# A change to a kernel

A Trainium2 kernel in raw Bass. Each change is traced through the code before it is run; then its result is given, and at the end why.

## The inputs

From the reference program:

~~~python
kernel_name = 'mk_seq_postln_d1_jaxref_r8_7190a7'
_drawn_inputs = setup_inputs
def setup_inputs(seed: int=0):
    np.random.seed(seed)
    _w = jnp.asarray
    def _L0_attn_setup():
        import jax, jax.numpy as jnp
        import numpy as np
        B, T, C, H = (2, 256, 128, 16)
        R = 32
        LORA_SCALE = 0.5
        HD = C // H
        def lora_linear(x, w, b, la, lb):
            return x @ w.T + b + LORA_SCALE * (x @ la.T @ lb.T)
        key = jax.random.key(seed)
        ks = jax.random.split(key, 8)
        std = 0.02
        return {'x': jax.random.normal(ks[0], (B, T, C), jnp.float32), 'w_attn': jax.random.normal(ks[1], (3 * C, C), jnp.float32) * std, 'b_attn': jnp.zeros((3 * C,), jnp.float32), 'la_attn': jax.random.normal(ks[2], (R, C), jnp.float32) * std, 'lb_attn': jax.random.normal(ks[3], (3 * C, R), jnp.float32) * std, 'w_proj': jax.random.normal(ks[4], (C, C), jnp.float32) * std, 'b_proj': jnp.zeros((C,), jnp.float32), 'la_proj': jax.random.normal(ks[5], (R, C), jnp.float32) * std, 'lb_proj': jax.random.normal(ks[6], (C, R), jnp.float32) * std}
    _L0_attn_in = _L0_attn_setup()
    def _L0_ffn_setup():
        import jax, jax.numpy as jnp
        import numpy as np
        NUM_EXPERTS = 8
        TOP_K = 2
        B, T, D, F = (4, 256, 128, 352)
        key = jax.random.key(seed)
        ks = jax.random.split(key, 5)
        return {'x': jax.random.normal(ks[0], (B, T, D), dtype=jnp.float32), 'router_w': jax.random.normal(ks[1], (D, NUM_EXPERTS), dtype=jnp.float32) * 0.02, 'gate_proj': jax.random.normal(ks[2], (NUM_EXPERTS, D, F), dtype=jnp.float32) * 0.02, 'up_proj': jax.random.normal(ks[3], (NUM_EXPERTS, D, F), dtype=jnp.float32) * 0.02, 'down_proj': jax.random.normal(ks[4], (NUM_EXPERTS, F, D), dtype=jnp.float32) * 0.02}
    _L0_ffn_in = _L0_ffn_setup()
    _d = {'L0_attn_x': _L0_attn_in['x'], 'L0_attn_w_attn': _L0_attn_in['w_attn'], 'L0_attn_b_attn': _L0_attn_in['b_attn'], 'L0_attn_la_attn': _L0_attn_in['la_attn'], 'L0_attn_lb_attn': _L0_attn_in['lb_attn'], 'L0_attn_w_proj': _L0_attn_in['w_proj'], 'L0_attn_b_proj': _L0_attn_in['b_proj'], 'L0_attn_la_proj': _L0_attn_in['la_proj'], 'L0_attn_lb_proj': _L0_attn_in['lb_proj'], 'L0_ffn_router_w': _L0_ffn_in['router_w'], 'L0_ffn_gate_proj': _L0_ffn_in['gate_proj'], 'L0_ffn_up_proj': _L0_ffn_in['up_proj'], 'L0_ffn_down_proj': _L0_ffn_in['down_proj']}
    _x0 = _d['L0_attn_x']
    _d['L0_attn_x'] = jax.random.normal(jax.random.fold_in(jax.random.key(seed), 1), (4, 512, 128), dtype=_x0.dtype)
    del _x0
    return _d
def setup_inputs(seed=0):
    import zlib
    import numpy as np
    out = dict(_drawn_inputs(seed))
    spreads = {'L0_attn_b_attn': (0.0, 0.398), 'L0_attn_b_proj': (0.0, 0.1)}
    factors = {'L0_attn_w_attn': 8.0,
     'L0_attn_la_attn': 8.0,
     'L0_attn_lb_attn': 8.0,
     'L0_attn_la_proj': 8.0,
     'L0_attn_lb_proj': 8.0,
     'L0_ffn_router_w': 8.0,
     'L0_ffn_gate_proj': 8.0,
     'L0_ffn_up_proj': 8.0,
     'L0_ffn_down_proj': 8.0}
    for name, (base, spread) in spreads.items():
        noise = np.random.default_rng([zlib.crc32(name.encode()), seed]).standard_normal(out[name].shape)
        drawn = base * np.exp(spread * noise) if base else spread * noise
        out[name] = jnp.asarray(drawn.astype(out[name].dtype))
    for name, factor in factors.items():
        out[name] = (out[name] * factor).astype(out[name].dtype)
    return out
~~~

## The kernel

This version passes the check below. Parts that the changes do not touch are left out, as marked.

~~~python
from contextlib import ExitStack
import math
import concourse.bass as bass
from concourse import mybir
ALU = mybir.AluOpType
ACT = mybir.ActivationFunctionType
F32 = mybir.dt.float32
BF16 = mybir.dt.bfloat16
I32 = mybir.dt.int32
U32 = mybir.dt.uint32
AX_X = mybir.AxisListType.X
P = 128
# ... lines 13 to 18 left out
):
    B, T, C = x.shape
    H = 16
    D = C // H
    LORA_R = la_attn.shape[0]
    LORA_SCALE = 0.5
    SCALE = float(D) ** -0.5
    EPS = 1e-5
    NEG = -3.0e38
    E = router_w.shape[1]
# ... lines 29 to 31 left out
    TB = T // P
    HQ = 4
    QPB = H // HQ
# ... lines 35 to 45 stand in the diff
    MAX_TILES = TOKENS // P
    ET = (2 * TOKENS + E * (P - 1)) // P
    def sure_tiles(batches):
        return -(-(2 * batches * T - E * (P - 1)) // P)
    TILES_FROM = (0, sure_tiles(B - 2), sure_tiles(B - 1), ET)
    PHASES = len(TILES_FROM) - 1
    ROW = C + 2
    NO_ROW = 1 << 20
    ONE_ONE = 0x3F803F80
# ... lines 55 to 61 stand in the diff
    with ExitStack() as ctx:
# ... lines 63 to 66 left out
        def sem(name):
            return ctx.enter_context(nc.semaphore(name))
# ... lines 69 to 82 left out
        before = sb("before", [P, P], BF16)
# ... lines 84 to 87 left out
        ones_rows = sb("ones_rows", [PARTS, QPB * 2 * T], BF16)
# ... lines 89 to 110 left out
        Qs = sb("Qs", [P, G, 2, T], BF16)
        Ks = sb("Ks", [P, G, 2, T], BF16)
# ... lines 113 to 181 left out
        parts = [early_parts[:, 0], early_parts[:, 1], late_parts[:, 0], late_parts[:, 1]]
# ... lines 183 to 194 left out
        ys = take(OUT_RING * C).rearrange("p (n c) -> p n c", n=OUT_RING)
        back = Qs[:, :, :, :].rearrange("p g c t -> p (g c t)").bitcast(F32)[:, 0:2 * B * TB * C].rearrange("p (b j t c) -> p b j t c", b=B, j=2, t=TB)
        slot = [pb(f"slot{i}", [P, 2 * T]) for i in range(3)]
        pvo = pb("pvo", [P, T])
        misc = pb("misc", [P, T])
        miscb = misc[:, :].bitcast(BF16)
        def bank(b):
            return misc[:, :] if b < B - 1 else slot[2][:, T:2 * T]
# ... lines 203 to 209 stand in the diff
        qk_out, v_out = sem("qk_out"), sem("v_out")
# ... lines 211 to 216 stand in the diff
        mT_full, mT_copied = sem("mT_full"), sem("mT_copied")
# ... lines 218 to 227 left out
        router_full, scores_copied, hot_ready, gap_ready, egap_ready = sem("router_full"), sem("scores_copied"), sem("hot_ready"), sem("gap_ready"), sem("egap_ready")
# ... lines 229 to 236 left out
        xg_loaded = [sem(f"xg_loaded{i}") for i in range(RING)]
# ... lines 238 to 240 left out
        y_scattered = [sem(f"y_scattered{i}") for i in range(RING)]
        back_loaded = [sem(f"back_loaded{i}") for i in range(B)]
        first_added, shift_ready, norm2, last_half, out_stored = sem("first_added"), sem("shift_ready"), sem("norm2"), sem("last_half"), sem("out_stored")
        S_UNITS = [(3, 0, 2), (3, 2, 2), (2, 0, 2), (2, 2, 2), (1, 0, 4), (0, 0, 4)]
        T_UNITS = [(0, 0, 2), (0, 2, 2), (1, 0, 2), (1, 2, 2), (2, 0, 4), (3, 0, 4)]
        NU = len(S_UNITS)
        MASKED_FROM = G - 2
# ... lines 248 to 251 left out
        def s_view(u, n):
            qb, _, heads = S_UNITS[u]
            return slot[n][:, :].rearrange("p (a c k) -> p a c k", a=2, k=[128, 256, 512, 512][qb])[:, :, 0:heads // 2, 0:(qb + 1) * P]
        def t_view(u, n):
            kb, _, heads = T_UNITS[u]
            return slot[n][:, :].rearrange("p (a c k) -> p a c k", a=2, k=[512, 512, 256, 128][kb])[:, :, 0:heads // 2, 0:PW[kb]]
        def p_view(par, kb):
            return Pt[:, par, POFF[kb]:POFF[kb] + HQ * PW[kb]].rearrange("p (h q) -> p h q", h=HQ)
# ... lines 260 to 273 stand in the diff
        def expert_steps(eng, step):
            for s in range(LOOP_FROM):
                step(s, s % RING)
            with eng.Fori(0, (LOOP_ENDS - LOOP_FROM) // RING) as i:
                for r in range(RING):
                    step(RING * i + (LOOP_FROM + r), (LOOP_FROM + r) % RING)
            for s in range(LOOP_ENDS, ET + 2):
                step(s, s % RING)
        block = ctx.enter_context(nc.Block())
        @block.sync
        def _(sp):
# ... lines 285 to 287 left out
            sp.dma_start(LA[:, 0, :], la_attn).then_inc(la_loaded, 16)
# ... lines 289 to 294 stand in the diff
                stack_rows(sp, b, s, 1)
                sp.wait_ge(low_out[s], b + 1)
                stack_rows(sp, b, s, 2)
# ... lines 298 to 306 stand in the diff
                    sp.dma_start(GUW[:, e, w, :], src[e]).then_inc(experts_loaded, 16)
                full = F // P
# ... lines 309 to 321 stand in the diff
                store_maxrows(g)
            for g in range(4, 6):
                load_parts(3, g - 4)
                store_maxrows(g)
            sp.wait_ge(v_out, B)
            sp.wait_ge(stacks_loaded[2], 16 * STACK_DMAS)
            for g in range(6, G):
                store_maxrows(g)
                if g == 6 + E // 2:
                    sp.wait_ge(stacks_loaded[3], 16 * STACK_DMAS)
# ... lines 332 to 335 left out
            def load_rows(j):
                ring = j % RING
                at = first_row(j)
                if j >= RING:
                    sp.wait_ge(y_scattered[ring], 16 * (j // RING))
                sp.dma_start(xg[:, ring, :], rows_scratch[bass.ds(at, P), :]).then_inc(xg_loaded[ring], 16)
# ... lines 342 to 345 left out
            for j in range(TILES_FROM[1]):
# ... lines 347 to 356 stand in the diff
            sp.wait_ge(tables_ready[2], 1)
            sp.wait_ge(scattered[B - 1], 2 * TB * 16)
            sp.wait_ge(filled, 16 * E)
            for j in range(TILES_FROM[2], ET):
                load_rows(j)
            for r in range(RING):
                sp.wait_ge(y_scattered[r], 16 * len(range(r, ET, RING)))
# ... lines 364 to 373 left out
        def _(pool):
# ... lines 375 to 382 left out
            pool.affine_select(out=middle, in_=middle, compare_op=ALU.not_equal, fill=1.0,
                               base=0, pattern=[[-1, HALF]], channel_multiplier=1).then_inc(ident0, 1)
            pool.wait_ge(ident0, 4)
            pool.affine_select(out=middle, in_=middle, compare_op=ALU.not_equal, fill=1.0,
                               base=-HALF, pattern=[[-1, HALF]], channel_multiplier=1).then_inc(consts_ready, 1)
            upper = tri[0:HALF, :]
# ... lines 389 to 394 left out
            upper = tri_after[0:HALF, :]
            pool.affine_select(out=upper, in_=upper, compare_op=ALU.is_ge, fill=NEG,
                               base=-HALF, pattern=[[1, P]], channel_multiplier=-1).then_inc(mask_ready, 1)
            pool.memset(ones_rows[:, :].bitcast(I32), ONE_ONE).then_inc(ones_ready, 1)
# ... lines 399 to 409 stand in the diff
            pool.memset(done_tiles[:, :], 0.0)
# ... lines 411 to 426 left out
                               base=0, pattern=[[1, E], [-1, E]], channel_multiplier=0)
# ... lines 428 to 433 stand in the diff
                    last = pool.tensor_tensor(X[:, t, :], X[:, t, :], bp_rows[:, :], ALU.add)
                last.then_inc(xb_ready, 1)
            def value_bias(b):
                pool.wait_ge(values_out, b + 1)
                for t in range(TB):
                    last = pool.tensor_tensor(V9[:, QPB * b:QPB * (b + 1), t, :, 0:D],
                                              values[:, b, t * C:(t + 1) * C].rearrange("p (i h d) -> p i h d", i=QPB, h=HQ),
                                              bv_rows[:, :].rearrange("p (i h d) -> p i h d", i=QPB, h=HQ), ALU.add)
# ... lines 442 to 456 left out
            def select(g, kb):
                pool.wait_ge(exp_done, NU * g + [2, 4, 5, 6][kb])
# ... lines 459 to 474 left out
            def scatter_rows(b, n):
                j, t = n // TB, n % TB
                if n == 0:
                    pool.wait_ge(place_ready, b + 1)
                    pool.wait_ge(numbered, b + 1)
                pool.indirect_dma_start(rows_scratch, bass.IndirectOffsetOnAxis(place[:, b % 2, j, t:t + 1], 0),
                                        rows[:, b % 2, j, t, :], None).then_inc(scattered[b], 16)
# ... lines 482 to 554 left out
            def scatter_results(j, ring):
                wait_counted(ys_ready, j + 1)
                pool.indirect_dma_start(chosen_scratch, bass.IndirectOffsetOnAxis(xg[:, ring, C:C + 1].bitcast(U32), 0),
                                        ys[:, ring % OUT_RING, :], None, bounds_check=2 * TOKENS - 1,
                                        oob_is_err=False).then_inc(y_scattered[ring], 16)
# ... lines 560 to 562 left out
            for j in range(LOOP_FROM):
# ... lines 564 to 576 stand in the diff
            for j in range(ET // RING * RING, ET):
                scatter_results(j, j % RING)
# ... lines 579 to 591 left out
        def _(act):
# ... lines 593 to 600 left out
            def copy_xT(b):
# ... lines 602 to 604 left out
                act.activation(xT[:, b % 2, :], misc[:, :], ACT.Copy).then_inc(xT_out, 1)
            def copy_high(b, s, src):
                act.wait_ge((q_full, k_full)[s], b + 1)
                act.activation(parts[b][:, s, 0, :], src, ACT.Identity, bias=bqk[:, s:s + 1]).then_inc(high_out[s], 1)
# ... lines 609 to 614 left out
            copy_xT(1)
# ... lines 616 to 629 stand in the diff
            copy_high(2, 0, pvo[:, :])
            copy_high(2, 1, misc[:, :])
            copy_values(2, pvo[:, :])
            copy_xT(3)
            copy_high(3, 0, pvo[:, :])
# ... lines 635 to 637 left out
            def copy_pv(g):
# ... lines 639 to 641 left out
                act.activation(pvs[:, :], pvo[:, :], ACT.Copy).then_inc(pvs_copied, 1)
# ... lines 643 to 655 left out
            def copy_scores(b):
                act.wait_ge(router_full, b + 1)
                act.activation(sc[:, :, :].rearrange("p t e -> p (t e)"), bank(b)[:, 0:TB * E], ACT.Copy).then_inc(scores_copied, 1)
# ... lines 659 to 661 left out
            def exp(g, u):
                kb, h0, heads = T_UNITS[u]
# ... lines 664 to 693 left out
            act.wait_ge(low_out[0], 2)
            act.wait_ge(low_out[1], 2)
# ... lines 696 to 698 left out
            def silu(s, two):
                act.wait_ge(gate_full, s + 1)
                if not isinstance(s, int) or s >= 2:
                    act.wait_ge(h_ready, s - 1)
                act.activation(sg[:, two, :], slot[two][:, 0:F], ACT.Silu).then_inc(silu_done, 1)
            def weigh(j, ring, freed):
                act.wait_ge(y_full, j + 1)
                if freed is not None:
                    act.wait_ge(y_scattered[(ring - OUT_RING) % RING], freed)
                act.activation(ys[:, ring % OUT_RING, :], pvo[:, 0:C], ACT.Copy, scale=xg[:, ring, C + 1:C + 2]).then_inc(ys_ready, 1)
# ... lines 709 to 722 stand in the diff
                    if s == 4:
                        normed(B - 1)
                    if s == 5:
# ... lines 726 to 731 stand in the diff
                for t in range(TB if b < B - 1 else TB // 2):
# ... lines 733 to 736 left out
        def _(dve):
            chain = [0]
            def link(instruction):
                instruction.then_inc(dchain, 1)
# ... lines 741 to 746 stand in the diff
                              ALU.mult).then_inc(weights_out, 1)
            dve.wait_ge(weights_full, 2)
            for j in range(2):
                dve.tensor_copy(WT[:, j, :].rearrange("p (a d g) -> p a d g", a=2, d=D),
                                slot[2][:, j * C:(j + 1) * C].rearrange("p (g a d) -> p a d g", a=2, d=D))
            dve.tensor_copy(WT[:, 2, :], slot[2][:, 2 * C:3 * C]).then_inc(weights_out, 1)
            def split(b, s, out):
                high, mid, low = (parts[b][:, s, e, :] for e in range(PARTS))
                dve.wait_ge(high_out[s], b + 1)
# ... lines 756 to 762 left out
                dve.tensor_copy(mid, out).then_inc(mid_out[s], 1)
                dve.wait_ge(mid_out[s], b + 1)
                dve.tensor_tensor(low, out, mid, ALU.subtract).then_inc(low_out[s], 1)
            for b in range(2):
                for s in range(2):
                    split(b, s, rest[:, s, :])
                if b == 0:
                    dve.wait_ge(weights_full, 3)
                    dve.tensor_copy(WPT[:, :], pvo[:, 0:C]).then_inc(weights_out, 1)
            def row_max(g, u):
                qb, h0, heads = S_UNITS[u]
# ... lines 774 to 778 left out
            def normalize(g):
# ... lines 780 to 782 left out
                dve.reciprocal(rl[:, :, :], v[:, :, :, D]).then_inc(rl_ready, 1)
# ... lines 784 to 805 left out
            def choose(b):
                dve.wait_ge(scores_copied, b + 1)
                for t in range(TB):
                    last = dve.max(top[:, t, :], sc[:, t, :])
                link(last)
                for t in range(TB):
                    last = dve.max_index(topi[:, t, :], top[:, t, :], sc[:, t, :])
                dve.tensor_tensor(gap[:, :], top[:, :, 1], top[:, :, 0], ALU.subtract).then_inc(gap_ready, 1)
                link(last)
                link(dve.tensor_copy(topf[:, :, :].rearrange("p j t -> p t j"), topi[:, :, 0:2]))
                for j in range(2):
                    last = dve.tensor_tensor(hot[:, j], lanes[:, :, :],
                                             topf[:, j, :].rearrange("p (t a) -> p t a", a=1).broadcast_to([P, TB, E]), ALU.is_equal)
                link(last)
                link(dve.tensor_tensor(hots[:, :, :], hot[:, 0], hot[:, 1], ALU.add))
                with nc.allow_low_precision(reason="counts up to four are exact in bf16"):
                    dve.tensor_reduce(hot_sum[:, :], hots[:, :, :].rearrange("p t e -> p e t"), AX_X, ALU.add).then_inc(hot_ready, 1)
            def place_rows(b):
                dve.wait_ge(egap_ready, b + 1)
                link(dve.tensor_scalar(gap[:, :], egap[:, :], 1.0, None, ALU.add))
                link(dve.reciprocal(gap[:, :], gap[:, :]))
                dve.tensor_copy(rows[:, b % 2, 0, :, C + 1], gap[:, :])
                dve.tensor_tensor(rows[:, b % 2, 1, :, C + 1], gap[:, :], egap[:, :], ALU.mult)
                dve.wait_ge(prefix_full, b + 1)
                if b >= 1:
                    dve.tensor_copy(counts[:, b - 1], bank(b)[:, TB * E:TB * E + E]).then_inc(counted, 1)
                for j in range(2):
                    last = dve.tensor_tensor(ranks[:, j], hot[:, j], bank(b)[:, 0:TB * E].rearrange("p (t e) -> p t e", e=E), ALU.mult)
                last.then_inc(prefix_read, 1)
                dve.wait_ge(prefix_read, b + 1)
                link(dve.tensor_reduce(rank[:, :, :], ranks[:, :, :, :], AX_X, ALU.add))
                dve.tensor_tensor(carry[:, :], carry[:, :], hot_sum[:, :], ALU.add)
                if b >= 2:
                    dve.wait_ge(scattered[b - 2], 2 * TB * 16)
                dve.scalar_tensor_tensor(out=place[:, b % 2], in0=topf[:, :, :], scalar=float(REGION), in1=rank[:, :, :],
                                         op0=ALU.mult, op1=ALU.add).then_inc(place_ready, 1)
            def tables(p):
                first, n = TILES_FROM[p], TILES_FROM[p + 1] - TILES_FROM[p]
                ends_all = p == PHASES - 1
                past_p, pastn_p = past[:, 0:n, :], pastn[:, 0:n, :]
                expert_p, first_p, behind_p = expert_f[:, 0:n], first_f[:, 0:n], behind[:, 0:n]
                dve.wait_ge(counted, p + 1)
                link(dve.scalar_tensor_tensor(out=over[:, :, :], in0=steps16[:, :, :], scalar=0.0 if ends_all else float(P - 1),
                                              in1=counts[:, p].rearrange("p (e a) -> p e a", a=1).broadcast_to([P, E, MAX_TILES]),
                                              op0=ALU.add, op1=ALU.is_lt))
                link(dve.tensor_reduce(ntiles[:, :], over[:, :, :], AX_X, ALU.add))
                dve.tensor_tensor(to_next[:, :], ntiles[:, :], done_tiles[:, 1:E + 1], ALU.subtract)
                link(dve.tensor_tensor(left[:, :], ntiles[:, :], done_tiles[:, 0:E], ALU.subtract))
                link(dve.tensor_tensor(prod8[:, :, :], lower[:, :, :], left[:, :].rearrange("p (a e) -> p a e", a=1).broadcast_to([P, E, E]), ALU.mult))
                link(dve.tensor_reduce(ends[:, :], prod8[:, :, :], AX_X, ALU.add))
                link(dve.tensor_tensor(past_p, tile_no[:, 0:n, :], ends[:, :].rearrange("p (a e) -> p a e", a=1).broadcast_to([P, n, E]), ALU.is_ge))
                link(dve.tensor_tensor(pastn_p, past_p, to_next[:, :].rearrange("p (a e) -> p a e", a=1).broadcast_to([P, n, E]), ALU.mult))
                dve.tensor_reduce(expert_p, past_p, AX_X, ALU.add)
                link(dve.tensor_reduce(first_p, pastn_p, AX_X, ALU.add))
                link(dve.scalar_tensor_tensor(out=first_p, in0=tile_no[:, 0:n, 0], scalar=done_tiles[:, 0:1], in1=first_p,
                                              op0=ALU.add, op1=ALU.subtract))
                if ends_all:
                    link(dve.tensor_scalar(behind_p, first_p, -1.0, ntiles[:, E - 1:E], ALU.mult, ALU.add))
                    link(dve.tensor_tensor(behind_p, behind_p, past[:, 0:n, E - 1], ALU.mult))
                    link(dve.tensor_tensor(first_p, first_p, behind_p, ALU.add))
                    link(dve.tensor_scalar(expert_p, expert_p, float(E - 1), None, ALU.min))
                link(dve.tensor_scalar(first_p, first_p, float(P), None, ALU.mult))
                dve.tensor_copy(expert_of[:, first:first + n], expert_p)
                dve.scalar_tensor_tensor(out=row_of[:, first:first + n], in0=expert_p, scalar=float(REGION), in1=first_p,
                                         op0=ALU.mult, op1=ALU.add).then_inc(tables_ready[p], 1)
                if not ends_all:
                    link(dve.tensor_tensor(started[:, :], ends[:, :], left[:, :], ALU.subtract))
                    link(dve.tensor_scalar(started[:, :], started[:, :], -1.0, float(n), ALU.mult, ALU.add))
                    link(dve.scalar_tensor_tensor(out=now[:, :], in0=started[:, :], scalar=0.0, in1=left[:, :], op0=ALU.max, op1=ALU.min))
                    link(dve.tensor_tensor(done_tiles[:, 0:E], done_tiles[:, 0:E], now[:, :], ALU.add))
            def fills():
                link(dve.tensor_tensor(fill_f[:, :], counts[:, PHASES - 1], region_f[:, :], ALU.add))
                dve.tensor_copy(fill_row[:, :], fill_f[:, :]).then_inc(fills_ready, 1)
            def step(g):
                k, b, scores = g % 4, g // 4 - 1, g + 2 < G
                for u in range(NU):
# ... lines 882 to 895 left out
                    if u == 3 and g < 4:
                        if g >= 1:
                            dve.wait_ge(low_out[(g - 1) % 2], 2 + (g + 1) // 2)
# ... lines 899 to 903 left out
            for b in range(2):
                dve.wait_ge(stacks_loaded[b], 16 * STACK_DMAS)
# ... lines 906 to 910 left out
                step(g)
# ... lines 912 to 918 stand in the diff
                    dve.wait_ge(gu_full, j - 1)
                dve.tensor_copy(xgT[:, two, :], misc[:, 0:P]).then_inc(xgT_ready, 1)
            def copy_hT(j, two):
                dve.wait_ge(hT_full, j + 1)
                if not isinstance(j, int) or j >= 2:
# ... lines 924 to 931 left out
            def expert_step(s, m):
                static = isinstance(s, int)
                if not static or s + 1 < ET:
                    copy_xT(s + 1, (m + 1) % 2)
                if static and s == 0:
# ... lines 937 to 956 stand in the diff
            def shift(b):
# ... lines 958 to 977 left out
        def _(pe):
            def transpose_x(b):
                pe.wait_ge(x_loaded[b], 16)
                if b:
                    pe.wait_ge(xT_out, b)
# ... lines 983 to 995 left out
            pe.wait_ge(weights_out, 1)
# ... lines 997 to 999 left out
            def project_qk(b, s, dst):
                pe.matmul(dst, WT[:, s, :], xT[:, b % 2, :], start=True, stop=True).then_inc((q_full, k_full)[s], 1)
# ... lines 1002 to 1005 left out
            pe.wait_ge(weights_out, 2)
            pe.wait_ge(xT_out, 1)
            project_qk(0, 0, slot[0][:, 0:T])
            project_qk(0, 1, slot[0][:, T:2 * T])
            pe.wait_ge(xT_out, 2)
# ... lines 1011 to 1017 left out
            pe.matmul(pvo[:, 0:C], LA[:, 1, :], lbT[:, 3, :], start=False, stop=True, skip_group_check=True).then_inc(weights_full, 1)
            def half(tile, a):
                return tile[HALF * a:HALF * (a + 1)]
            def mask_piece(dst, rows_, piece):
                n, width = dst.shape[1], dst.shape[2]
                return dst, rows_, piece.rearrange("p (o k) -> p o k", o=1).broadcast_to([HALF, n, width])
            def scores_q(g, u):
                qb, h0, heads = S_UNITS[u]
                v = s_view(u, q_slot(g, u))
                for a in range(2):
                    dst, picked, mask = mask_piece(v[:, a, :, qb * P:(qb + 1) * P], half(pick, a)[:, HALF:3 * HALF], half(tri, a))
                    pe.matmul(dst, picked, mask, start=True, stop=False, skip_group_check=True)
                for a in range(2):
                    dst, picked, mask = mask_piece(v[:, a, :, qb * P + HALF:(qb + 1) * P], half(pick, a)[:, 0:P], half(tri, a)[:, 0:HALF])
                    pe.matmul(dst, picked, mask, start=False, stop=False, skip_group_check=True)
# ... lines 1033 to 1040 stand in the diff
                masked = g >= MASKED_FROM
                kb, h0, heads = T_UNITS[u]
                v = t_view(u, k_slot(g, u))
                if masked:
# ... lines 1045 to 1047 left out
                    for a in range(2):
                        dst, picked, mask = mask_piece(v[:, a, :, 0:HALF], half(pick, a)[:, HALF:3 * HALF], half(tri_after, a)[:, HALF:P])
                        pe.matmul(dst, picked, mask, start=False, stop=False, skip_group_check=True)
# ... lines 1051 to 1058 stand in the diff
                pe.wait_ge(mparts_ready, g + 1)
                pe.transpose(miscb[0:MAX_ROWS, 0:P], mparts[:, g % 2].rearrange("p a e c t -> p (a e c t)"), identb[:, :]).then_inc(mT_full, 1)
            def weighted_values(g, kb):
                if g >= MASKED_FROM:
                    pe.wait_ge(exp_done, NU * g + [2, 4, 5, 6][kb])
                else:
                    pe.wait_ge(selected, TB * g + kb + 1)
                if kb == 0:
                    pe.wait_ge(pvs_copied, g)
                for h in range(HQ):
                    last = pe.matmul(pvo[32 * h:32 * h + D + 1, kb * P:T], V9[:, g, kb, h, :], p_view(g % 2, kb)[:, h, :],
# ... lines 1070 to 1077 left out
            def transpose_y(b):
                pe.wait_ge(y_done, QPB * b + QPB)
# ... lines 1080 to 1087 left out
            def transpose_x1(b):
                pe.wait_ge(x1_ready, b + 1)
                for t in range(TB):
                    last = pe.transpose(bank(b)[:, t * P:(t + 1) * P], rows[:, b % 2, 0, t, 0:C], identf[:, :])
                last.then_inc(x1T_full, 1)
# ... lines 1093 to 1099 left out
            def count_before(b):
                pe.wait_ge(hot_ready, b + 1)
                pe.matmul(bank(b)[:, 0:TB * E], before[:, :], hots[:, :, :].rearrange("p t e -> p (t e)"), start=True, stop=False, skip_group_check=True)
                for t in range(TB - 1):
                    n = TB - 1 - t
                    pe.matmul(bank(b)[:, (t + 1) * E:TB * E].rearrange("p (t e) -> p t e", e=E), onesb[:, :],
                              hots[:, t:t + 1, :].broadcast_to([P, n, E]), start=False, stop=False, skip_group_check=True)
                pe.matmul(bank(b)[:, 0:TB * E].rearrange("p (t e) -> p t e", e=E), onesb[:, :],
                          carry[:, :].rearrange("p (a e) -> p a e", a=1).broadcast_to([P, TB, E]), start=False, stop=False, skip_group_check=True)
                pe.matmul(bank(b)[:, TB * E:TB * E + E], onesb[:, :], carry[:, :], start=False, stop=False, skip_group_check=True)
                pe.matmul(bank(b)[:, TB * E:TB * E + E], onesb[:, :], hot_sum[:, :], start=False, stop=True,
                          skip_group_check=True).then_inc(prefix_full, 1)
            def step(g):
# ... lines 1113 to 1165 left out
                if g >= 1:
                    pe.wait_ge(mT_copied, g + 2)
                    if k == 2 and ended:
                        pe.wait_ge(scores_copied, b + 1)
# ... lines 1170 to 1179 left out
            def last_step(g):
# ... lines 1181 to 1203 left out
                if k == 2:
# ... lines 1205 to 1208 left out
                    pe.wait_ge(scores_copied, b + 1)
# ... lines 1210 to 1217 left out
                slot_free(5)
# ... lines 1219 to 1225 stand in the diff
                    if n >= 3:
                        pe.wait_ge(max_done, n - 2)
                    elif n == 0:
                        pe.wait_ge(low_out[1], 1)
                    elif n == 1:
                        pe.wait_ge(values_out, 2)
                    else:
# ... lines 1233 to 1244 stand in the diff
                        transpose_x(3)
                    if n == NU:
                        pe.wait_ge(values_out, 3)
                        pe.wait_ge(xT_out, 4)
                        project_qk(3, 0, pvo[:, :])
                    if n == NU + 2:
                        transpose_max(0)
                    if n == NU + 3:
                        pe.wait_ge(qk_out, 3)
                        project_qk(3, 1, pvo[:, :])
# ... lines 1255 to 1266 stand in the diff
                if g == 4:
# ... lines 1268 to 1271 left out
            def transpose_rows(j, ring):
                if isinstance(j, int):
                    pe.wait_ge(xg_loaded[ring], 16 * (j // RING + 1))
                else:
                    pe.wait_ge(xg_loaded[ring], 16 * ((j - ring) // RING + 1))
                if not isinstance(j, int) or j >= 1:
                    pe.wait_ge(xgT_ready, j)
                pe.transpose(misc[:, 0:P], xg[:, ring, 0:C], identf[:, :]).then_inc(xgT_full, 1)
# ... lines 1280 to 1304 left out
            def expert_step(s, m):
                static = isinstance(s, int)
                if static and s + 1 == TILES_FROM[1]:
                    pe.wait_ge(tables_ready[1], 1)
                if (s == 0 or s == LOOP_ENDS) if static else m == LOOP_FROM % RING:
                    experts.clear()
                    experts[m] = expert_number(s)
                if not static or s + 1 < ET:
                    transpose_rows(s + 1, (m + 1) % RING)
                if not static or s < ET:
                    gate_up(s, m % 2, experts[m])
                if static:
                    if s == 0:
# ... lines 1318 to 1323 stand in the diff
                if not static or 1 <= s <= ET:
                    transpose_hidden(s - 1, (m - 1) % 2)
                if not static or s >= 2:
                    if (m - 2) % RING not in experts:
                        experts[(m - 2) % RING] = expert_number(s - 2)
                    down(s - 2, m % 2, experts[(m - 2) % RING])
                if static:
# ... lines 1331 to 1342 stand in the diff
            weighted_values(G - 1, 1)
# ... lines 1344 to 1373 left out
~~~

## The check

Each version is built for the chip and then run in the instruction-level simulator with its race detector on. The run must end, and the outputs must be finite and agree with the reference within bounds. A version can fail by a data race, a semaphore race, a deadlock, NaN or inf, wrong values, a read of memory that it has not written, or a refusal by the build. The simulator fills memory that was never written with NaN and refuses most reads of bytes that still belong to an earlier tile. The race detector takes semaphore waits and drains, with what follows from them, as order. Queue order serves between TensorE's matmuls and transposes, except in the row-tile case below; on another engine it does not order a compute instruction's write after an earlier compute instruction's read, whatever the distance. It also counts as data races, when nothing orders them, two engines on one PSUM bank and 32-partition quadrant, reads included; two matmuls from different row tiles of one tiling mode into one bank and quadrant; and two Pool instructions in which different Q7 cores both read or both write the same 16 partitions, the cores being counted from each operand's start partition. A wait on an engine's compute instruction covers its earlier compute instructions. Most reads of SBUF or PSUM bytes last written under another tensor's name are refused, padding included.

## Change 1, to the kernel above

~~~diff
--- before.py
+++ after.py
@@ -35,11 +35,10 @@
     G = B * QPB
     PARTS = 3
     PRODUCTS = 6
-    ROWS = D * PRODUCTS
-    ALL_ROWS = ROWS + PARTS
     Q_PARTS = (0, 0, 0, 1, 1, 2)
     K_PARTS = (0, 1, 2, 0, 1, 0)
     HALF = P // 2
+    BLOCK = HALF // D
     FC = [(c, min(P, F - c)) for c in range(0, F, P)]
     NFC = len(FC)
     REGION = TOKENS + 2 * P
@@ -55,7 +54,7 @@
     RING = 8
     OUT_RING = 4
     POOL_ADDS = (1, 2, 3)
-    assert (T, C, TB, QPB) == (512, P, 4, 4) and PARTS + D * PRODUCTS <= HALF
+    assert (T, C, TB, QPB) == (512, P, 4, 4) and PRODUCTS < BLOCK and PARTS <= D
     x_tiles = x.rearrange("b (t p) c -> p (b t) c", p=P)
     out_tiles = out.rearrange("b (t p) c -> p (b t) c", p=P)
     chosen = chosen_scratch.rearrange("(j t p) c -> j p t c", j=2, p=P)
@@ -203,7 +202,8 @@
         lb_loaded, w_loaded, la_loaded, late_loaded, bqk_loaded = sem("lb_loaded"), sem("w_loaded"), sem("la_loaded"), sem("late_loaded"), sem("bqk_loaded")
         x_loaded = [sem(f"x_loaded{b}") for b in range(B)]
         consts_ready, ident_ready, ident0, mask_ready = sem("consts_ready"), sem("ident_ready"), sem("ident0"), sem("mask_ready")
-        ones_ready, ones_loaded, masks_loaded = sem("ones_ready"), sem("ones_loaded"), sem("masks_loaded")
+        ones_ready, masks_loaded = sem("ones_ready"), sem("masks_loaded")
+        ones_loaded = [sem(f"ones_loaded{b}") for b in range(B)]
         weights_full, weights_out = sem("weights_full"), sem("weights_out")
         xT_full, xT_out = sem("xT_full"), sem("xT_out")
         q_full, k_full, v_full = sem("q_full"), sem("k_full"), sem("v_full")
@@ -211,6 +211,7 @@
         split_rest, values_out = sem("split_rest"), sem("values_out")
         high_out, mid_out, low_out = ([sem(f"{part}_out{s}") for s in range(2)] for part in ("high", "mid", "low"))
         stacks_loaded = [sem(f"stacks_loaded{b}") for b in range(B)]
+        cleared = [sem(f"cleared{b}") for b in range(B)]
         scores_for_max, max_done = sem("scores_for_max"), sem("max_done")
         scores_for_exp, exp_done = sem("scores_for_exp"), sem("exp_done")
         mchain, mparts_ready = sem("mchain"), sem("mparts_ready")
@@ -260,14 +261,18 @@
         def number_column(b, j):
             return rows[:, b % 2, j, :, C:C + 1].rearrange("p t a -> p (t a)").bitcast(I32)
         LATE_DMAS = 4
-        STACK_DMAS = 2 * 2 * PRODUCTS
+        STACK_DMAS = 2 * PRODUCTS
         def stack_rows(eng, b, s, part):
             for e in range(PRODUCTS):
                 if (Q_PARTS, K_PARTS)[s][e] == part:
-                    for a in range(2):
-                        row = HALF * a + D * e
-                        eng.dma_start((Qs, Ks)[s][row:row + D, QPB * b:QPB * (b + 1)].rearrange("p g c t -> p (g c t)"),
-                                      parts[b][HALF * a:HALF * (a + 1), s, part, :]).then_inc(stacks_loaded[b], 16)
+                    eng.dma_start((Qs, Ks)[s][e:P:BLOCK, QPB * b:QPB * (b + 1)].rearrange("p g c t -> p (g c t)"),
+                                  parts[b][:, s, part, :]).then_inc(stacks_loaded[b], 16)
+        def free_rows(a):
+            return slice(HALF * a + PRODUCTS, HALF * a + PRODUCTS + BLOCK * PARTS, BLOCK)
+        def clear_stacks(eng, b):
+            for stack in (Qs, Ks):
+                last = eng.memset(stack[:, QPB * b:QPB * (b + 1)].rearrange("p g c t -> p (g c t)").bitcast(I32), 0)
+            last.then_inc(cleared[b], 1)
         LOOP_FROM = 16
         assert TILES_FROM[1] < LOOP_FROM <= TILES_FROM[2]
         LOOP_ENDS = LOOP_FROM + (ET - 1 - LOOP_FROM) // RING * RING
@@ -289,6 +294,7 @@
             for b in range(1, B):
                 sp.dma_start(X[:, b * TB:(b + 1) * TB, :], x_tiles[:, b * TB:(b + 1) * TB, :]).then_inc(x_loaded[b], 16)
             def load_parts(b, s):
+                sp.wait_ge(cleared[b], 1)
                 sp.wait_ge(high_out[s], b + 1)
                 stack_rows(sp, b, s, 0)
                 sp.wait_ge(mid_out[s], b + 1)
@@ -298,9 +304,8 @@
             def store_maxrows(g):
                 sp.wait_ge(mT_copied, g + 1)
                 for a in range(2):
-                    row = HALF * a + ROWS
                     n = MAX_ROWS // 2
-                    sp.dma_start(Qs[row:row + PARTS, g].rearrange("e c (t q) -> e (c t) q", q=P),
+                    sp.dma_start(Qs[free_rows(a), g].rearrange("e c (t q) -> e (c t) q", q=P),
                                  mT[n * a:n * (a + 1), g % 2, :]).then_inc(maxrows[g % 2], 16)
             def load_expert(e):
                 for w, src in enumerate((gate_proj, up_proj)):
@@ -309,13 +314,12 @@
                 sp.dma_start(DW[:, e, 0:full, :], down_proj[e, 0:full * P, :].rearrange("(k p) c -> p k c", p=P)).then_inc(experts_loaded, 16)
                 sp.dma_start(DW[0:F - full * P, e, full, :], down_proj[e, full * P:F, :]).then_inc(experts_loaded, 16)
             load_parts(0, 0)
+            sp.wait_ge(low_out[1], 1)
+            stack_rows(sp, 0, 1, 1)
+            stack_rows(sp, 0, 1, 2)
             load_parts(1, 0)
-            sp.wait_ge(high_out[1], 2)
-            stack_rows(sp, 1, 1, 0)
+            load_parts(1, 1)
             store_maxrows(0)
-            sp.wait_ge(low_out[1], 2)
-            stack_rows(sp, 1, 1, 1)
-            stack_rows(sp, 1, 1, 2)
             store_maxrows(1)
             for g in range(2, 4):
                 load_parts(2, g - 2)
@@ -347,10 +351,12 @@
                 load_rows(j)
             sp.wait_ge(tables_ready[1], 1)
             sp.wait_ge(scattered[B - 2], 2 * TB * 16)
-            for j in range(TILES_FROM[1], TILES_FROM[2]):
+            for j in range(TILES_FROM[1], TILES_FROM[2] - E // 2):
                 load_rows(j)
             sp.wait_ge(fills_ready, 1)
             for e in range(E):
+                if e % 2 == 0:
+                    load_rows(TILES_FROM[2] - E // 2 + e // 2)
                 at = sp.value_load(fill_row[0:1, e:e + 1], min_val=e * REGION, max_val=e * REGION + TOKENS)
                 sp.dma_start(rows_scratch[bass.ds(at, 2 * P), :].rearrange("(p a) c -> p (a c)", a=2),
                              fill[:, :, :].rearrange("p a c -> p (a c)")).then_inc(filled, 16)
@@ -399,11 +405,12 @@
             pool.wait_ge(mask_ready, 2)
             for mask in (tri, tri_after):
                 pool.dma_start(mask[HALF:P, :], mask[0:HALF, :]).then_inc(masks_loaded, 16)
-            pool.wait_ge(ones_ready, 1)
-            for a in range(2):
-                row = HALF * a + ROWS
-                pool.dma_start(Ks[row:row + PARTS].rearrange("p (b g) c t -> p b (g c t)", b=B),
-                               ones_rows[:, :].rearrange("p (o t) -> p o t", o=1).broadcast_to([PARTS, B, QPB * 2 * T])).then_inc(ones_loaded, 16)
+            def load_ones(b):
+                pool.wait_ge(ones_ready, 1)
+                pool.wait_ge(cleared[b], 1)
+                for a in range(2):
+                    pool.dma_start(Ks[free_rows(a), QPB * b:QPB * (b + 1)].rearrange("p g c t -> p (g c t)"), ones_rows[:, :]).then_inc(ones_loaded[b], 16)
+            load_ones(0)
             pool.memset(carry[:, :], 0.0)
             pool.memset(minus_half[:, :], -0.5)
             pool.memset(euler[:, :], math.e)
@@ -428,6 +435,9 @@
             pool.memset(fill[:, :, :], 0.0).then_inc(ident0, 1)
             pool.wait_ge(ident0, 8)
             pool.memset(fill[:, :, C:C + 1].bitcast(I32), NO_ROW).then_inc(lists_ready, 1)
+            for b in range(1, B):
+                clear_stacks(pool, b)
+                load_ones(b)
             def add_bias(b):
                 pool.wait_ge(xT_full, b + 1)
                 for t in range(b * TB, (b + 1) * TB):
@@ -564,13 +574,13 @@
                 scatter_results(j, j % RING)
                 if j == 0:
                     inverse_deviation(B - 1)
-                if j == 2:
+                if j == 1:
                     number_rows(B - 1)
-                if j == 4:
+                if j == 3:
                     power_gap()
-                if 7 <= j < 7 + TB:
-                    scatter_rows(B - 1, 2 * (j - 7))
-                    scatter_rows(B - 1, 2 * (j - 7) + 1)
+                if 5 <= j < 5 + TB:
+                    scatter_rows(B - 1, 2 * (j - 5))
+                    scatter_rows(B - 1, 2 * (j - 5) + 1)
             with pool.Fori(0, ET // RING - LOOP_FROM // RING) as i:
                 for r in range(RING):
                     scatter_results(RING * i + (LOOP_FROM + r), r)
@@ -616,14 +626,11 @@
             act.wait_ge(bqk_loaded, 32)
             copy_high(0, 0, slot[0][:, 0:T])
             copy_high(0, 1, slot[0][:, T:2 * T])
+            act.wait_ge(cleared[0], 1)
             act.wait_ge(high_out[1], 1)
             stack_rows(act, 0, 1, 0)
             copy_high(1, 0, slot[2][:, 0:T])
             copy_high(1, 1, slot[2][:, T:2 * T])
-            act.wait_ge(mid_out[1], 1)
-            stack_rows(act, 0, 1, 1)
-            act.wait_ge(low_out[1], 1)
-            stack_rows(act, 0, 1, 2)
             copy_values(0, slot[1][:, T:2 * T])
             copy_values(1, slot[1][:, 0:T])
             copy_xT(2)
@@ -709,14 +716,6 @@
             def expert_step(s, m):
                 if not isinstance(s, int) or s < ET:
                     silu(s, m % 2)
-                if not isinstance(s, int) or s >= 2:
-                    j = s - 2
-                    ring = (m - 2) % RING
-                    if isinstance(s, int):
-                        freed = 16 * ((j - OUT_RING) // RING + 1) if j >= OUT_RING else None
-                    else:
-                        freed = 16 * ((j - OUT_RING - (ring - OUT_RING) % RING) // RING + 1)
-                    weigh(j, ring, freed)
                 if isinstance(s, int):
                     if s == 1:
                         copy_yT(B - 1)
@@ -726,6 +725,14 @@
                         copy_x1(B - 1)
                     if s == 6:
                         copy_scores(B - 1)
+                if not isinstance(s, int) or s >= 2:
+                    j = s - 2
+                    ring = (m - 2) % RING
+                    if isinstance(s, int):
+                        freed = 16 * ((j - OUT_RING) // RING + 1) if j >= OUT_RING else None
+                    else:
+                        freed = 16 * ((j - OUT_RING - (ring - OUT_RING) % RING) // RING + 1)
+                    weigh(j, ring, freed)
             expert_steps(act, expert_step)
             for b in range(B):
                 act.wait_ge(shift_ready, b + 1)
@@ -741,6 +748,7 @@
                 chain[0] += 1
                 dve.wait_ge(dchain, chain[0])
             dve.memset(pvo[:, :], 0.0)
+            clear_stacks(dve, 0)
             dve.memset(V9[:, :, :, :, D:D + 1], 1.0)
             dve.wait_ge(weights_full, 1)
             dve.tensor_scalar(lbT[:, :, :].rearrange("r j p -> r (j p)"), slot[1][0:LORA_R, 0:T], LORA_SCALE, None,
@@ -912,7 +920,6 @@
             step(G - 2)
             tables(0)
             step(G - 1)
-            tables(1)
             def copy_xT(j, two):
                 dve.wait_ge(xgT_full, j + 1)
                 if not isinstance(j, int) or j >= 2:
@@ -937,20 +944,23 @@
                     normalize(G - 1)
                 if not static or 1 <= s <= ET:
                     copy_hT(s - 1, (m - 1) % 2)
+                if static:
+                    if s == 6:
+                        choose(B - 1)
+                    if s == 7:
+                        place_rows(B - 1)
+                        fills()
                 if not static or s < ET:
                     hidden(s, m % 2)
                 if static:
+                    if s == 1:
+                        tables(1)
                     if s == 2:
                         residual(B - 1)
                         deviations(B - 1)
                     if s == 3:
                         shift_mean(B - 1)
-                    if s == 6:
-                        choose(B - 1)
                     if s == 8:
-                        place_rows(B - 1)
-                        fills()
-                    if s == 9:
                         tables(2)
             copy_xT(0, 0)
             expert_steps(dve, expert_step)
@@ -1033,8 +1043,8 @@
                 for c in range(heads // 2):
                     for a in range(2):
                         row = HALF * a
-                        last = pe.matmul(v[:, a, c, :], Qs[row:row + ROWS, g, h0 // 2 + c, qb * P:(qb + 1) * P],
-                                         Ks[row:row + ROWS, g, h0 // 2 + c, 0:(qb + 1) * P],
+                        last = pe.matmul(v[:, a, c, :], Qs[row:row + HALF, g, h0 // 2 + c, qb * P:(qb + 1) * P],
+                                         Ks[row:row + HALF, g, h0 // 2 + c, 0:(qb + 1) * P],
                                          start=False, stop=True, skip_group_check=True)
                 last.then_inc(scores_for_max, 1)
             def scores_k(g, u):
@@ -1051,8 +1061,8 @@
                 for c in range(heads // 2):
                     for a in range(2):
                         row = HALF * a
-                        last = pe.matmul(v[:, a, c, :], Ks[row:row + ALL_ROWS, g, h0 // 2 + c, kb * P:(kb + 1) * P],
-                                         Qs[row:row + ALL_ROWS, g, h0 // 2 + c, kb * P:T], start=not masked, stop=True,
+                        last = pe.matmul(v[:, a, c, :], Ks[row:row + HALF, g, h0 // 2 + c, kb * P:(kb + 1) * P],
+                                         Qs[row:row + HALF, g, h0 // 2 + c, kb * P:T], start=not masked, stop=True,
                                          skip_group_check=masked)
                 last.then_inc(scores_for_exp, 1)
             def transpose_max(g):
@@ -1219,7 +1229,12 @@
                 scores_k(g, 5)
             pe.wait_ge(consts_ready, 2)
             pe.wait_ge(masks_loaded, 32)
+            pe.wait_ge(weights_out, 3)
+            pe.wait_ge(xT_out, 3)
+            project_qk(2, 0, pvo[:, :])
+            project_qk(2, 1, misc[:, :])
             pe.wait_ge(stacks_loaded[0], 16 * STACK_DMAS)
+            pe.wait_ge(ones_loaded[0], 32)
             for g in range(2):
                 for u in range(NU):
                     n = NU * g + u
@@ -1233,12 +1248,6 @@
                         pe.wait_ge(low_out[1], 2)
                     scores_q(g, u)
                     if n == 1:
-                        pe.wait_ge(weights_out, 3)
-                        pe.wait_ge(xT_out, 3)
-                        project_qk(2, 0, pvo[:, :])
-                    if n == 2:
-                        project_qk(2, 1, misc[:, :])
-                    if n == 4:
                         pe.wait_ge(qk_out, 1)
                         project_values(2, pvo[:, :])
                         pe.wait_ge(qk_out, 2)
@@ -1255,12 +1264,12 @@
                     if n == NU + 5:
                         pe.wait_ge(mT_copied, 1)
                         project_values(3, misc[:, :])
-            pe.wait_ge(ones_loaded, 32)
             for g in range(G - 2):
                 if g % 4 == 0:
                     pe.wait_ge(v_out, g // 4 + 1)
                 if g % 4 == 2:
                     pe.wait_ge(stacks_loaded[(g + 2) // 4], 16 * STACK_DMAS)
+                    pe.wait_ge(ones_loaded[(g + 2) // 4], 32)
                 if g == 0:
                     pe.wait_ge(qk_out, 4)
                     pe.wait_ge(values_out, B)
@@ -1318,6 +1327,11 @@
                         transpose_pv(G - 1)
                     if s == 2:
                         project(B - 1)
+                    if s == 5:
+                        transpose_x1(B - 1)
+                    if s == 7:
+                        pe.wait_ge(scores_copied, B)
+                        count_before(B - 1)
                 ends_body = s == LOOP_FROM - 1 or s >= ET - 1 if static else m == (LOOP_FROM - 1) % RING
                 if not ends_body:
                     experts[(m + 1) % RING] = expert_number(s + 1)
@@ -1331,12 +1345,7 @@
                     if s == 1:
                         transpose_y(B - 1)
                     if s == 5:
-                        transpose_x1(B - 1)
-                    if s == 6:
                         route(B - 1)
-                    if s == 8:
-                        pe.wait_ge(scores_copied, B)
-                        count_before(B - 1)
                     if s == LOOP_FROM - 1:
                         pe.wait_ge(tables_ready[2], 1)
             pe.wait_ge(experts_loaded, 16 * 4 * E)
~~~

### Trace

1. Hunks in order.
- Constants: `ROWS`, `ALL_ROWS` go; `BLOCK = 64 // 8 = 8`. The assert becomes 6 < 8 and 3 <= 8.
- Semaphores: `ones_loaded` becomes one per batch; `cleared[b]` is new.
- `stack_rows`: one DMA per product over partitions `e:P:BLOCK`; `STACK_DMAS` goes from 24 to 12. `free_rows` and `clear_stacks` are new.
- SP: `cleared` wait, new `store_maxrows` rows, batch 0 K parts 1 and 2 moved here from ACT, `load_parts(1, 1)` before `store_maxrows(0)`.
- SP tail: four `load_rows` placed among the fills.
- Pool: `load_ones(b)`, clears for batches 1 to 3, tail work at j = 1, 3, 5.
- ACT: a `cleared[0]` wait, two stack calls removed, `weigh` after the batch 3 copies.
- DVE: `clear_stacks(dve, 0)`; `tables(1)` at s = 1; `choose` and `place_rows` before `hidden`; `tables(2)` at s = 8.
- PE: 64-row products, early `project_qk(2, ...)`, `ones_loaded` waits, batch 3 routing earlier.

2. Layout. The source has 128 partitions of 512, 65536 elements; the destination has 16 partitions of 4*2*512 = 4096, also 65536. `WT` is ordered `(a d g)`, so source partition 64a+8d+i goes to flat row 8a+d, at partition e+8(8a+d) = 64a+8d+e. For e = 5 the rows are 5, 13, ..., 125: sixteen. Q and K use the same row for the same (d, e), so the contraction pairs correctly.

3. Free rows. `free_rows(0)` is slice(6, 30, 8): 6, 14, 22. `free_rows(1)` is 70, 78, 86. No product uses residue 6 or 7. Maxima: 3 rows of 8*128 from 24 rows of `mT`. Ones: [3, 4096] from `ones_rows` [3, 4096]. All shapes agree.

4. Does the 64-row `scores_q` now add the maxima? `Qs` free rows hold zeros until `store_maxrows(g)`, which waits for `mT_copied >= g + 1`; that copy follows `transpose_max(g)`, which uses the maxima of group g. Thus 0*1 is added in the max pass, and `scores_k` gets the maxima times one. Rows of residue 7 and the unused residue 6 rows are 0*0. The same wait orders the DMA write after the PE reads.

5. Are all 64 rows written before being read? `clear_stacks` writes all 128 partitions of both tensors for batch b, and its `last.then_inc(cleared[b], 1)` covers the first memset. SP waits in `load_parts`; ACT has `act.wait_ge(cleared[0], 1)`; Pool waits in `load_ones`. PE waits for `stacks_loaded[0]`, `ones_loaded[0] >= 32`, and at g = 2, 6, 10 for index 1, 2, 3, ahead of scores of group g+2 = 4, 8, 12. This closes both writing and ordering. The int32 memsets cover 2048 words each, aligned, in SBUF.

6. Counts. `K_PARTS` uses part 0 three times, part 1 twice, part 2 once: six; Q also six. Batch 0 K: ACT gives three, SP gives three after `low_out[1] >= 1`. That increment is later on DVE than mid, and `split` waits on mid first, so the part 1 source is complete. Total 12*16 = 192, as waited. The two removed ACT waits are replaced by this one.

7. Partition step of eight in a DMA. The Trainium skill requires a one-row step in dim 0 for compute operands; for DMA it says the partition comes from dim 0 only and bans partition steps in later dims. Here the stepping is in dim 0. Matmul operands start at 0 or 64 with 64 contiguous rows, as the mask matmuls do.

8. Early projection. PE waits for `weights_out >= 3` (the `WPT` read of `pvo` is done) and `xT_out >= 3` (ACT's read of `misc` is done). `copy_xT(2)` follows value copies fed by earlier PE work. In the code before, nothing in the group loop ahead of n == 1 transposes x for batch 2, so that transpose lies earlier. DVE reaches `weights_out` 3 after `split(0, ...)`, needing no scores. No cycle there.

9. The risky one: PE now waits for `qk_out` 1 and 2 after n = 1 instead of n = 4. If `misc` is released only after a row maximum of unit 2 or higher, PE would never issue that unit. The lines that raise `qk_out` are left out. What is known: the old PE had issued units 0 to 4, with n = 4 needing `max_done` 2, which fits a release after unit 1 as well as later ones. Unit 1 is issued before the new wait. The printed lines show no cycle; this stays a residual risk.

10. Clears on Pool for batches 1 to 3 sit before all work that depends on projections; `load_ones(0)` waits only for DVE's second instruction. `load_parts(1, 0)` therefore gets its `cleared[1]`. Aliases placed on these tensors early would be in left-out lines; the printed `back` is a late use.

11. Tile ranges: sure_tiles(2) = 9, sure_tiles(3) = 17, ET = 39. `tables(1)` at s = 1 waits `counted` 2, from batch 2. PE needs `tables_ready[1]` at s = 8, SP after nine loads. Order of phases 0, 1, 2 on the shared scratch is unchanged.

12. Batch 3 chain. ACT `weigh(0)` at s = 2 lets Pool pass j = 0, giving the deviation for DVE's s = 3 and `normed` at s = 4. PE s = 5: `transpose_x1`; ACT s = 5: `copy_x1`, then `weigh(3)`. Of ACT's weighings, PE's `down(3)` needs only the earlier `weigh(2)`, then `route`. ACT s = 6 copies scores after `silu(6)`. DVE s = 6 chooses. PE s = 7 counts on `hot_ready` 4, before `transpose_hidden(6)`; DVE's s = 6 needs nothing from there. `copy_hT(6)` follows, then `place_rows`.

13. `place_rows` needs `egap_ready` 4 from Pool j = 3, which needs `ys_ready` 4, `weigh(3)` at s = 5, and `gap_ready` from s = 6. Met. Pool j = 5 needs `weigh(5)` at s = 7: `freed` asks for the scatter of 1, already issued. `place_ready` comes at DVE s = 7. No cycle. `number_rows` at j = 1 keeps its own waits, whose body is mostly left out.

14. SP tail: loads 9 to 12 need scatters 1 to 4; `fills_ready` comes at s = 7. Loads 13 to 16 need scatters 5 to 8, and row 13 is first needed at PE s = 12. Sixteen is loaded before fills 6 and 7, needed by s = 15. Do fills hit tiles being loaded? Fills begin at the full count of an expert, while phase 1 tiles lie within the counts of batches 0 to 2. They are disjoint.

15. PSUM in the tail: batch 3 uses `slot[2][:, T:2 * T]`; `misc`, `pvo`, `slot[0]` and `slot[1]` serve the experts. `count_before` opens after `scores_copied` 4, so the bank's reader is finished.

16. Weighing: layout, clearing, counts and tail all close. The riskiest new access is the full 64-row read in `scores_q`, closed by `cleared[b]` plus the stack and ones waits. The remaining doubt is the hidden `qk_out` producer, which would mean a hang. Forecast: it passes.

Verdict before the run: it passes the check (chance of passing: 80 in 100).

### Result

The version passed the check.

## Why change 1 passed

A near version failed with a data race:

~~~text
RaceCondition: Single-core race (core 0)
WRITE(Ks) without proper synchronization with prior op READ(Ks) which is PE instruction #41, but this WRITE is only synchronized with PE instructions through #0. The current op is SDMA packets on SWDGE queue 0 (qPoolDynamic) engines 0,1,2 (#3 on engine 0).
Prior Instruction I-3384 :  PE Matmult out=[dt.float32@slot0_set:[[1024, 128], [1, 512]]] in=[dt.bfloat16@Ks_set:[[16384, 64], [1, 512]], dt.bfloat16@Qs_set+384:[[16384, 64], [1, 128]]] start_tensor_calc=False stop_tensor_calc=True tile_size=(64, 128) tile_position=(0, 0) 
[cut]
~~~

From that version to this one:

~~~diff
--- before.py
+++ after.py
@@ -203,5 +203,6 @@
         x_loaded = [sem(f"x_loaded{b}") for b in range(B)]
         consts_ready, ident_ready, ident0, mask_ready = sem("consts_ready"), sem("ident_ready"), sem("ident0"), sem("mask_ready")
-        ones_ready, ones_loaded, masks_loaded = sem("ones_ready"), sem("ones_loaded"), sem("masks_loaded")
+        ones_ready, masks_loaded = sem("ones_ready"), sem("masks_loaded")
+        ones_loaded = [sem(f"ones_loaded{b}") for b in range(B)]
         weights_full, weights_out = sem("weights_full"), sem("weights_out")
         xT_full, xT_out = sem("xT_full"), sem("xT_out")
@@ -405,4 +406,10 @@
             for mask in (tri, tri_after):
                 pool.dma_start(mask[HALF:P, :], mask[0:HALF, :]).then_inc(masks_loaded, 16)
+            def load_ones(b):
+                pool.wait_ge(ones_ready, 1)
+                pool.wait_ge(cleared[b], 1)
+                for a in range(2):
+                    pool.dma_start(Ks[free_rows(a), QPB * b:QPB * (b + 1)].rearrange("p g c t -> p (g c t)"), ones_rows[:, :]).then_inc(ones_loaded[b], 16)
+            load_ones(0)
             pool.memset(carry[:, :], 0.0)
             pool.memset(minus_half[:, :], -0.5)
@@ -431,10 +438,5 @@
             for b in range(1, B):
                 clear_stacks(pool, b)
-            pool.wait_ge(ones_ready, 1)
-            for b in range(B):
-                pool.wait_ge(cleared[b], 1)
-            for a in range(2):
-                pool.dma_start(Ks[free_rows(a)].rearrange("p (b g) c t -> p b (g c t)", b=B),
-                               ones_rows[:, :].rearrange("p (o t) -> p o t", o=1).broadcast_to([PARTS, B, QPB * 2 * T])).then_inc(ones_loaded, 16)
+                load_ones(b)
             def add_bias(b):
                 pool.wait_ge(xT_full, b + 1)
@@ -1233,4 +1235,5 @@
             project_qk(2, 1, misc[:, :])
             pe.wait_ge(stacks_loaded[0], 16 * STACK_DMAS)
+            pe.wait_ge(ones_loaded[0], 32)
             for g in range(2):
                 for u in range(NU):
@@ -1262,5 +1265,4 @@
                         pe.wait_ge(mT_copied, 1)
                         project_values(3, misc[:, :])
-            pe.wait_ge(ones_loaded, 32)
             for g in range(G - 2):
                 if g % 4 == 0:
@@ -1268,4 +1270,5 @@
                 if g % 4 == 2:
                     pe.wait_ge(stacks_loaded[(g + 2) // 4], 16 * STACK_DMAS)
+                    pe.wait_ge(ones_loaded[(g + 2) // 4], 32)
                 if g == 0:
                     pe.wait_ge(qk_out, 4)
~~~

`scores_q` used to read `Qs[row:row + ROWS, ...]` with ROWS = 8*6 = 48. The ones rows began at 48, outside that read, so one `ones_loaded` wait ahead of the `scores_k` loop was enough. The change moves the ones rows to 6, 14, 22 and 70, 78, 86 of `Ks`, and widens the read to `row + HALF`, 64 rows. Each half's ones rows now lie inside the read; the move alone would put them inside even a 48-row read. Every max-pass matmul that reads `Ks` now has to be ordered with the ones DMA of its batch.

Two lines do that: `pe.wait_ge(ones_loaded[0], 32)` before the first groups, and `pe.wait_ge(ones_loaded[(g + 2) // 4], 32)` at g = 2, 6, 10. Each target of 32 is the full count of the two DMAs in `load_ones(b)`.

The near version kept one semaphore and waited after those first groups. Its message names a Pool-queue DMA write to `Ks` against PE matmul I-3384, which reads 64 `Ks` rows and `Qs` at +384. That fits `scores_q(0, 0)` with qb = 3, c = 0; the DMA is likely the a = 0 one. The rule comes from the check and the message: a write must be ordered with another engine's prior read by waits or drains, with what follows from them. The free `Qs` rows are zero then, so the race was likely harmless in value (not run).

On a chip. No chip run of this version is shown, and a pass in the simulator leaves that open.

The trace in hindsight. The forecast was right. Step 5 decided it, by the `ones_loaded` waits ahead of the scores; step 16 names the 64-row read as the riskiest access. Step 10 is false in "`load_ones(0)` waits only for DVE's second instruction": `cleared[0]` is raised by the second memset of `clear_stacks`, DVE's third instruction after the `pvo` and `Qs` memsets, and `load_ones` also waits for `ones_ready`. The result settles the doubt of step 9, the unseen `qk_out` producer: no hang came. Steps 8, 9, 12 and 15 rested partly on left-out bodies.

To carry over. When a matmul's row range is widened, or rows are moved, so that it takes in rows that another DMA fills, check that the wait for that DMA precedes the first such read, or that the rows are written before and the DMA waits until those reads are done, even where the other operand's rows are zero.
